# A change to a kernel

A Trainium2 kernel in raw Bass. Each change is traced through the code before it is run; then its result is given, and at the end why.

## The inputs

From the reference program:

~~~python
kernel_name = 'mk_gnn_resnorm_d2_gnn_r32_baa2d3'
~~~

The reference program's inputs, by name, type and shape:

~~~text
x: float32 [3125, 128]
src: int32 [100000]
dst: int32 [100000]
edge_attr_16: float32 [100000, 16]
edge_attr_16_n2: float32 [100000, 16]
L0_gnn_Wq: float32 [128, 64]
L0_gnn_Wang_k: float32 [128, 16]
L0_gnn_Wlin_k: float32 [128, 64]
L0_gnn_W1k: float32 [16, 64]
L0_gnn_b1k: float32 [64]
L0_gnn_W2k: float32 [64, 64]
L0_gnn_Wang_v: float32 [128, 16]
L0_gnn_Wlin_v: float32 [128, 128]
L0_gnn_W1v: float32 [16, 64]
L0_gnn_b1v: float32 [64]
L0_gnn_W2v: float32 [64, 128]
L0_gnn_Wdot: float32 [8, 8]
L0_gnn_Wout: float32 [128, 128]
L1_gnn_W1: float32 [3, 128, 128]
L1_gnn_b1: float32 [3, 128]
L1_gnn_W2: float32 [3, 128, 128]
L1_gnn_b2: float32 [3, 128]
L1_gnn_gamma: float32 [3, 128]
L1_gnn_beta: float32 [3, 128]
~~~

## The kernel

This version passes the check below. Parts that the changes do not touch are left out, as marked.

~~~python
from contextlib import ExitStack
import concourse.bass as bass
from concourse import mybir
F32 = mybir.dt.float32
F16 = mybir.dt.float16
I32 = mybir.dt.int32
BF16 = mybir.dt.bfloat16
ALU = mybir.AluOpType
ACT = mybir.ActivationFunctionType
AX_X = mybir.AxisListType.X
def gnn(nc, x, src, dst, edge_attr, edge_sh, Wq, Wang_k, Wlin_k, W1k, b1k, W2k, Wang_v, Wlin_v, W1v, b1v, W2v,
        Wdot, Wout, L_W1, L_b1, L_W2, L_b2, L_gamma, L_beta, out):
    N, D = x.shape
    E = src.shape[0]
    A = edge_attr.shape[1]
    HID = W1k.shape[1]
    DK = W2k.shape[1]
    HD = Wdot.shape[0]
    H = DK // HD
    L = L_W1.shape[0]
    P = 125
    NB = N // P
    T = E // P
    G = 4
    GE = G * P
    IT = E // (2 * GE)
    CH = 16
    CG = -(-E // (GE * CH))
    CE = CG * GE
    CHH = CH * H
    CUT = 4
    DP = CH * CUT
    DE = CE // CUT
    DF = E // DE
    BUF = 10000
    PIECES = [(0, 4), (4, 7), (7, 10), (10, 13)]
    NC = E // GE
    JA = 2
# ... lines 39 to 42 left out
    SA = NCA + NWA - 1
    RB = NC + NB - 1
    SB = -(-RB // 16) * 16
    SK = (8, 4)
    QA, QB = SA // SK[0], SB // SK[1]
    PW = NB * WA
    GW = 500 // WA
    NPAIR = SA // 2
# ... lines 51 to 53 left out
    IDX = [(2, 50), (50, 100), (100, 150), (150, NC)]
    TERMS = 6
# ... lines 56 to 58 left out
    BIG = -1.0e30
    V1 = D // H + 1
    W = H * V1
# ... lines 62 to 64 left out
    with ctx:
# ... lines 66 to 73 left out
        pens = dram("pens", (3, CH * CE + 8), BF16)
# ... lines 75 to 79 left out
        ident = sb("ident", [128, 128])
# ... lines 81 to 99 left out
        Wout_sb = sb("Wout_sb", [D, D])
        LW1 = sb("LW1", [D, L, D])
        LW2 = sb("LW2", [D, L, D])
        Lvec = sb("Lvec", [D, 4, L])
# ... lines 104 to 120 left out
        idx_src = sb("idx_src", [P, NC * G], I32)
# ... lines 122 to 150 left out
        not_first = mark_mem[:, 0:CE // 2].bitcast(BF16)
        not_last = bufP[:, 0:CE]
        dst_pair = bufR[0:DP, 7850:7850 + DE + 1].bitcast(I32)
        dst_ends = sb("dst_ends", [DP, 2], I32)
        dst_ends_f = sb("dst_ends_f", [DP, 2])
        pen_rows = bufP[0:DP, 0:3 * DE].rearrange("p (w e) -> p w e", w=3)
# ... lines 157 to 196 left out
        bank = [ctx.enter_context(nc.psum_tensor(f"bank{i}", [128, 512], F32)) for i in range(8)]
        turned = bank[1][0:TERMS * A, :].bitcast(BF16)[:, 0:2 * G * PW_T].rearrange("p (r e) -> p r e", r=2 * G)
        srcR, dstR, hiA, dlA, okA = (bufA[0:QA, k * SK[0] * GA:(k + 1) * SK[0] * GA].rearrange("s (k e) -> s k e", k=SK[0]) for k in range(5))
        dstRB = alpha_em[0:QB, 0:SK[1] * GE].rearrange("s (k e) -> s k e", k=SK[1])
        startB = [alpha_em[0:QA, 2000:2000 + NCA], alpha_em[0:QB, 2000 + NCA:2000 + NCA + NC]]
        junk = alpha_em[0:QA, 2600:2600 + NCA]
        deg0, deg1 = (alpha_em[0:100, 3000 + k * 1000:4000 + k * 1000] for k in range(2))
        s_ident0, s_ident, s_iota, s_identb = (sem(n) for n in ("s_ident0", "s_ident", "s_iota", "s_identb"))
        s_zero, s_weights, s_node_weights, s_x_loaded, s_first_dst = (sem(n) for n in ("s_zero", "s_weights", "s_node_weights", "s_x_loaded", "s_first_dst"))
        s_chain, s_pad = sem("s_chain"), sem("s_pad")
        s_start, s_startB, s_steps, s_rows = (sem(n) for n in ("s_start", "s_startB", "s_steps", "s_rows"))
        s_rowsF, s_tabT, s_tab, s_walk_st, s_walk = (sem(n) for n in ("s_rowsF", "s_tabT", "s_tab", "s_walk_st", "s_walk"))
        s_keepr, s_keepT, s_goal = (sem(n) for n in ("s_keepr", "s_keepT", "s_goal"))
        s_deg0, s_degrees, s_degT, s_flagT, s_flag = (sem(n) for n in ("s_deg0", "s_degrees", "s_degT", "s_flagT", "s_flag"))
        s_wangT, s_wang, s_wparts, s_wst = (sem(n) for n in ("s_wangT", "s_wang", "s_wparts", "s_wst"))
        s_xnT, s_xn, s_qT, s_qTc, s_qn, s_qnc, s_qst = (sem(n) for n in ("s_xnT", "s_xn", "s_qT", "s_qTc", "s_qn", "s_qnc", "s_qst"))
        s_attributes, s_x_rows, s_values_st, s_dl, s_q_now = ([sem(f"{n}{q}") for q in range(2)] for n in ("s_attributes", "s_x_rows", "s_values_st", "s_dl", "s_q_now"))
        s_idx_x, s_idx0, s_idx = sem("s_idx_x"), sem("s_idx0"), sem("s_idx")
# ... lines 215 to 218 left out
        s_gated, s_values, s_k, s_qk, s_alpha = (sem(n) for n in ("s_gated", "s_values", "s_k", "s_qk", "s_alpha"))
        s_cnt0, s_marked, s_counted, s_taken, s_narrowed, s_dropped = (sem(n) for n in ("s_cnt0", "s_marked", "s_counted", "s_taken", "s_narrowed", "s_dropped"))
        s_adj_st, s_adj_res_st = ([sem(f"{n}{k}") for k in range(2)] for n in ("s_adj_st", "s_adj_res_st"))
        s_afree = sem("s_afree")
        s_dpair0, s_dpair, s_pen_rows, s_pen_st, s_pen, s_not_first, s_not_last = (sem(n) for n in ("s_dpair0", "s_dpair", "s_pen_rows", "s_pen_st", "s_pen", "s_not_first", "s_not_last"))
# ... lines 224 to 242 left out
        def within(g):
            return not isinstance(g, int) or g < NC
# ... lines 245 to 248 left out
        def by_row(a):
            return a.rearrange("p (r k j h) -> p k j r h", r=CH, k=CG, j=G)
# ... lines 251 to 253 left out
        NGRP = len(NG)
        assert len(NA) == NGRP
        LG = [(l, d) for l in range(L) for d in range(NGRP)]
# ... lines 257 to 262 stand in the diff
                sp.dma_start(first_dst[:, :], dst.rearrange("(o c e) -> o c e", o=1, e=GA)[:, :, 0]).then_inc(s_first_dst, 16)
            sp.wait_ge(s_deg0, 1)
            sp.dma_start(deg0.bitcast(I32), dst.rearrange("(p e) -> p e", p=100)).then_inc(s_degrees, 16)
            sp.dma_start(deg1.bitcast(I32)[0:99, :], dst[256:256 + 99000].rearrange("(p e) -> p e", p=99)).then_inc(s_degrees, 16)
# ... lines 267 to 282 stand in the diff
                     (b1c[HID:, :], b1v.rearrange("(a b) -> a b", b=1)),
                     (Wang_sb[:, 0, :], Wang_k), (Wang_sb[:, 1, :], Wang_v)]
# ... lines 285 to 295 stand in the diff
                    for w, tab in enumerate((c_i[k], w_i[k])):
                        sp.dma_start(walk_dram[k, w, 0:SK[k] * q].rearrange("(k q) -> q k", k=SK[k]), tab[:, :]).then_inc(s_walk_st, 16)
                sp.wait_ge(s_walk_st, 64)
# ... lines 299 to 309 stand in the diff
            sp.wait_ge(s_pen_rows, 1)
            with nc.allow_non_contiguous_dma(reason="a single value behind the rows"):
                sp.dma_start(pens[:, 0:DP * DE].rearrange("w (p e) -> p w e", e=DE), pen_rows).then_inc(s_pen_st, 16)
                sp.dma_start(pens[0:1, DP * DE:DP * DE + 1], pen_rows[DP - 1:DP, 1, 0:1]).then_inc(s_pen_st, 16)
            sp.wait_ge(s_qnc, len(range(0, NB, 8)) + 1)
            sp.dma_start(q_table.rearrange("b p c -> p b c"), q_rows).then_inc(s_qst, 16)
            sp.wait_ge(s_dl_rows, 1)
            sp.dma_start(local_dst.rearrange("(k q) (j p) -> q k j p", k=SK[1], j=G), dl_rows).then_inc(s_dl_st, 16)
# ... lines 318 to 321 left out
            def one(view, i):
                return view[bass.ds(i, 1)] if not isinstance(i, int) else view[i:i + 1]
            def load_dl(i, q):
                sp.dma_start(dl[:, q, :], one(dl_v, i)[0, q].partition_broadcast(128)).then_inc(s_dl[q], 16)
# ... lines 326 to 346 left out
            def load_es(i, q):
                sp.dma_start(es[:, q, 0, :, :], one(ea_v, i)[0, q]).then_inc(s_attributes[q], 16)
                sp.dma_start(es[:, q, 1, :, :], one(sh_v, i)[0, q]).then_inc(s_attributes[q], 16)
            def store(i, q):
                sp.wait_ge(s_values, done(2 * i + q))
                sp.sem_inc(s_pad, 1)
                sp.dma_start(one(v_v, i)[0, q], vo_rows[:, q, :]).then_inc(s_values_st[q], 16)
# ... lines 354 to 361 left out
            sp.wait_ge(s_qst, 16)
            sp.wait_ge(s_pen_st, 32)
            for r in range(CH):
                sp.dma_start(pen[r * H:(r + 1) * H, :], pens[0, r * CE:r * CE + CE + 1].partition_broadcast(H)).then_inc(s_pen, 16)
# ... lines 366 to 386 left out
            def slot(i, q, pairs):
# ... lines 388 to 392 left out
                for m, k, seen in pairs:
# ... lines 394 to 410 left out
            for k in range(2):
                sp.wait_ge(s_adj_st[k], 16 * NPAIR + 16)
                sp.wait_ge(s_adj_res_st[k], 16)
            with sp.If(over_sp["reg"]):
                for k in range(2):
                    sp.wait_ge(s_adj_res_st[k], 16 * NPAIR + 16)
                sp.sem_inc(s_pad, 1)
            sp.sem_inc(s_afree, 1)
            with sp.Fori(IT, SB // 2 - 1) as i:
                for q in range(2):
                    next_block(q, 2 * i + q)
# ... lines 422 to 427 stand in the diff
                for u in range(0, NV, 2):
                    c = sp.value_load(walkB[0:1, 0, bass.ds(NV * i + u, 1)], min_val=0, max_val=NC - 1)
                    sp.wait_ge(s_weighted, NV * i + u + 1)
# ... lines 431 to 438 left out
            for n, (l, d) in enumerate(LG):
# ... lines 440 to 442 left out
                elif n == 0:
                    sp.wait_ge(s_summed, SB + 4)
# ... lines 445 to 450 left out
            for k, (g, m) in enumerate(NG):
# ... lines 452 to 456 left out
        def _(pool):
            pool.memset(ident[:, :], 0.0).then_inc(s_ident0, 1)
            pool.wait_ge(s_ident0, 1)
            pool.affine_select(out=ident[:, :], in_=ident[:, :], compare_op=ALU.not_equal, fill=1.0, base=0,
# ... lines 461 to 464 left out
            for k, q in enumerate((QA, QB)):
                pool.iota(step_i[k][:, :], pattern=[[q, SK[k]]], base=0, channel_multiplier=1).then_inc(s_iota, 1)
            pool.iota(chunk_i[:, :], pattern=[[1, NCA]], base=0, channel_multiplier=0).then_inc(s_iota, 1)
            pool.iota(dummy_i[:, :], pattern=[[0, SA // DUMMY], [1, DUMMY]], base=NWA, channel_multiplier=0).then_inc(s_iota, 1)
            pool.wait_ge(s_steps, 1)
            for rws, table, ci, n, e in ((dstRB, dst, c_i[1], SK[1], GE), (dstR, dst, c_i[0], SK[0], GA), (srcR, src, c_i[0], SK[0], GA)):
# ... lines 471 to 477 stand in the diff
                for j in range(G):
                    pool.indirect_dma_start(xg[:, q * G + j, :], None, x,
                                            bass.IndirectOffsetOnAxis(ap=idx_slot[:, q, j:j + 1], axis=0)).then_inc(s_x_rows[q], 16)
# ... lines 481 to 504 left out
            for g in range(NC - 4, NC - 2):
# ... lines 506 to 509 left out
            with pool.Fori(0, SB // NV) as i:
                for u in range(NV):
                    c = pool.value_load(walkB[0:1, 0, bass.ds(NV * i + u, 1)], min_val=0, max_val=NC - 1)
                    pool.wait_ge(s_product, NV * i + u + 1)
                    pool.wait_ge(s_values_ld[u], 16 * i + 16)
                    e = alpha_em[:, bass.ds(c * (G * H), G * H)].rearrange("p (j h) -> p j h", j=G)
                    pool.tensor_tensor(gs[:, u % 4, :, :].rearrange("p j (h v) -> p j h v", h=H),
                                       v_ring[0:P, u, :].rearrange("p (j h v) -> p j h v", j=G, h=H),
                                       e.unsqueeze(3).to_broadcast([P, G, H, V1]), ALU.mult).then_inc(s_weighted, 1)
        @block.scalar
# ... lines 520 to 525 stand in the diff
                act.wait_ge(s_xnT, k + 1)
                act.copy(fT[:, g * P:(g + m) * P], bank[k % 2][:, 0:m * P]).then_inc(s_xn, 1)
            for k, (g, m) in enumerate(NG):
                act.wait_ge(s_qT, k + 1)
                act.copy(h1T[0:DK, g * P:(g + m) * P], bank[2 + k % 2][0:DK, 0:m * P]).then_inc(s_qTc, 1)
            def index_x(i, q, g):
                act.wait_ge(s_turned, two_ago(g))
                act.copy(idx_slot[:, q, :], idx_src[:, bass.ds(g * G, G)]).then_inc(s_idx_x, 1)
            act.wait_ge(s_idx0, 16)
            index_x(0, 0, 0)
            index_x(0, 1, 1)
            def copies(g, q):
                act.wait_ge(s_turned, done(g))
                act.wait_ge(s_gated, two_ago(g))
                act.copy(xT[:, q, :], bank[0][:, 0:GE]).then_inc(s_xTc, 1)
# ... lines 541 to 551 left out
            def relu(g, q):
                act.wait_ge(s_hidden, done(g))
                act.wait_ge(s_edges, two_ago(g))
                act.activation(hidT[:, q, :], bank[1][:, 0:GE], ACT.Relu, bias=b1c[:, 0:1]).then_inc(s_hidc, 1)
# ... lines 556 to 582 left out
            def narrow(m, k, seen):
                act.wait_ge(s_taken, m + 3)
                act.wait_ge(s_adj_st[k], 32 * seen + 16)
                act.copy(cnt_bf[:, k, :, :], cnt[:, k, :, :]).then_inc(s_narrowed, 1)
            def slot(i, q, pairs):
# ... lines 588 to 595 left out
                for m, k, seen in pairs:
                    narrow(m, k, seen)
# ... lines 598 to 600 left out
                for m, k, seen in pairs:
# ... lines 602 to 609 left out
            act.wait_ge(s_idx, 16 * len(IDX))
# ... lines 611 to 626 left out
            for m, k, seen in one_pair(IT - 1, 1):
                narrow(m, k, seen)
                puts(m, k)
            for q in range(2):
# ... lines 631 to 639 stand in the diff
                         bank[1][:, 0:GE].rearrange("c (j p) -> c j p", j=G)).then_inc(s_ala, 1)
            def weights(a, b):
                for k in range(a, b):
                    if k % 2 == 1:
                        act.wait_ge(s_eT, k + 1)
                        act.copy(by_row(alpha_em)[:, k], bank[5][0:P, :].rearrange("p (j r h) -> p j r h", j=G, r=CH)).then_inc(s_eTa, 1)
            for n, (a, b) in enumerate(PIECES):
                act.wait_ge(s_sub, n + 1)
                act.activation(al[:, a * GE:b * GE], al[:, a * GE:b * GE], ACT.Exp).then_inc(s_exp, 1)
# ... lines 649 to 651 left out
            with act.Fori(0, SB // NV) as i:
                for u in range(1, NV, 2):
                    c = act.value_load(walkB[0:1, 0, bass.ds(NV * i + u, 1)], min_val=0, max_val=NC - 1)
# ... lines 655 to 660 left out
            for k, (g, m) in enumerate(NG):
                act.wait_ge(s_nfT, k + 1)
                act.copy(fT[:, g * P:(g + m) * P], bank[k % 2][:, 0:m * P]).then_inc(s_nfc, 1)
            def roots(n0):
                for k, (g, m) in enumerate(NG):
# ... lines 666 to 671 left out
            def split(n0, of, wait, also=None):
                for k in range(NGRP + 1):
                    if k < NGRP:
                        g, m = NG[k]
                        wait(k)
                        act.copy(parts[:, g:g + m, 0, :], of(k, g, m)).then_inc(s_high, 1)
# ... lines 678 to 685 left out
            for l in range(L):
                for k, (g, m) in enumerate(NG):
                    act.wait_ge(s_mlp1, l * NGRP + k + 1)
                    act.activation(h1T[:, g * P:(g + m) * P], bank[2 + k % 2][:, 0:m * P], ACT.Relu,
                                   bias=Lvec[:, 0, l:l + 1]).then_inc(s_mlp1c, 1)
                    act.wait_ge(s_mlp2, l * NGRP + k + 1)
                    act.activation(h2T[:, g * P:(g + m) * P], bank[4 + k % 2][:, 0:m * P], ACT.Relu,
                                   bias=Lvec[:, 1, l:l + 1]).then_inc(s_mlp2c, 1)
# ... lines 694 to 698 left out
        def _(pe):
# ... lines 700 to 707 left out
            pe.matmul(bank[4][0:QB, 0:NC], lhsT=ones[:, 0:QB], rhs=start_row[1][:, :], start=True, stop=True).then_inc(s_startB, 1)
            pe.wait_ge(s_degT, 1)
            pe.transpose(bank[6][0:1, 0:100], flag_col[:, :], ident[0:100, 0:100]).then_inc(s_flagT, 1)
            pe.wait_ge(s_weights, 16 * (11 + H))
            for w in range(2):
                mm = pe.transpose(bank[7][0:A, w * D:(w + 1) * D], Wang_sb[:, w, :], ident[:, :])
            mm.then_inc(s_wangT, 1)
            pe.wait_ge(s_x_loaded, 16)
            for k, (g, m) in enumerate(NG):
                if k >= 2:
                    pe.wait_ge(s_xn, k - 1)
                for b in range(m):
                    mm = pe.transpose(bank[k % 2][:, b * P:(b + 1) * P], x_nm[:, g + b, :], ident[0:P, 0:P])
                mm.then_inc(s_xnT, 1)
            for k, (g, m) in enumerate(NG):
# ... lines 723 to 728 left out
            for k, g in enumerate(range(0, NB, 8)):
                if k >= 1:
                    pe.wait_ge(s_qnc, k)
                for b in range(g, min(g + 8, NB)):
# ... lines 733 to 749 stand in the diff
            pe.wait_ge(s_keepr, 1)
            for h in range(2):
# ... lines 752 to 757 stand in the diff
                pe.wait_ge(s_xTc, one_ago(g))
                if not first:
                    pe.wait_ge(s_qk, g - 2)
# ... lines 761 to 765 left out
                for j in range(G):
                    mm = pe.transpose(bank[0][:, j * P:(j + 1) * P], xg[:, q * G + j, :], ident[0:P, 0:P])
                mm.then_inc(s_turned, 1)
            def features(q, g):
                pe.wait_ge(s_sTc, done(g))
                pe.wait_ge(s_gated, one_ago(g))
                for w in range(2):
                    pe.matmul(bank[2 + w][:, 0:GE], lhsT=W_st[:, 1 + w, :], rhs=sT[:, q, 1, :], start=True, stop=True)
                pe.wait_ge(s_hidc, one_ago(g))
                pe.matmul(bank[1][:, 0:GE], lhsT=W_st[:, 0, :], rhs=sT[:, q, 0, :], start=True, stop=True).then_inc(s_hidden, 1)
            def edges(q, g):
# ... lines 777 to 780 left out
                for j in range(G):
                    e = slice(j * P, (j + 1) * P)
                    pe.matmul(pair_bank(j // 2)[:, j % 2, 0:DK + D], lhsT=hidT[:, q, e], rhs=W2c[:, :], start=True, stop=True)
                    pe.matmul(pair_bank(j // 2)[:, j % 2, DK + D:], lhsT=yk[:, q, e], rhs=Wlk[:, :], start=True, stop=True)
                    mm = pe.matmul(bank[6][0:P, j * D:(j + 1) * D], lhsT=yv[:, q, e], rhs=Wlv[:, :], start=True, stop=True)
                mm.then_inc(s_edges, 1)
            def count(m, k):
                pe.wait_ge(s_marked, m + 1)
                pe.wait_ge(s_taken, m + 2)
                for t in range(2):
                    for j in range(JA):
                        mm = pe.matmul(bank[4][0:P, t * PW:(t + 1) * PW], lhsT=ohl[:, k, t, j, :], rhs=ohp[:, k, t, j, :],
                                       start=(j == 0), stop=(j == JA - 1))
                mm.then_inc(s_counted, 1)
            def q_edges(i, k, s, o=bank[0]):
                pe.wait_ge(s_ohT, done(s))
                pe.wait_ge(s_q_now[k], 16 * i + 16)
                for j in range(G):
                    for t in range(QP):
                        mm = pe.matmul(o[0:P, j * DK:(j + 1) * DK], lhsT=ohT[:, k, j * P:(j + 1) * P],
                                       rhs=q_now[0:P, k, t * DK:(t + 1) * DK], start=(t == 0), stop=(t == QP - 1))
                mm.then_inc(s_q_edges, 1)
            def slot(i, q, pairs):
                g = 2 * i + q
                if within(g + 1):
                    features(1 - q, g + 1)
                edges(q, g)
                m, k, seen = pairs[0]
# ... lines 809 to 821 stand in the diff
            for q in range(2):
                slot(0, q, two_pairs(q))
            with pe.Fori(1, TWO // 2) as i:
# ... lines 825 to 832 left out
            pe.wait_ge(s_hidc, done(NC - 1))
            with pe.Fori(IT, SB // 2) as i:
# ... lines 835 to 837 left out
            for k in range(CG):
# ... lines 839 to 841 left out
                for j in range(G):
                    mm = pe.transpose(bank[k % 2][:, j * P:(j + 1) * P], relaid[:, k, j].rearrange("p r h -> p (r h)"), ident[0:P, 0:P])
                mm.then_inc(s_alT, 1)
            pe.wait_ge(s_endsd, 1)
            for w in range(4):
                mm = pe.transpose(bank[2][0:1, w * CHH:(w + 1) * CHH], ends[:, w:w + 1], ident[:, :])
            mm.then_inc(s_endT, 1)
            pe.wait_ge(s_rowE, 1)
            for w in range(2):
                mm = pe.matmul(bank[3][:, w:w + 1], lhsT=row_c[:, w, :], rhs=ones[:, 0:1], start=True, stop=True)
            mm.then_inc(s_carT, 1)
            for n, (a, b) in enumerate(PIECES):
                pe.wait_ge(s_exp, n + 1)
                for k in range(a, b):
                    if k >= 2:
                        pe.wait_ge(s_eTa if k % 2 else s_eTc, k // 2)
                    for j in range(G):
                        mm = pe.transpose(bank[4 + k % 2][0:P, j * CHH:(j + 1) * CHH], al[:, k * GE + j:(k + 1) * GE:G], ident[:, :])
                    mm.then_inc(s_eT, 1)
            with pe.Fori(0, SB // 4) as i:
                for u in range(4):
# ... lines 863 to 866 left out
                    for j in range(G):
                        mm = pe.matmul(bank[u][0:P, 0:W], lhsT=oh[:, u, j, :], rhs=gs[:, u, j, :], start=(j == 0), stop=(j == G - 1))
                    mm.then_inc(s_product, 1)
            def out_rows(k):
# ... lines 871 to 874 left out
                for b in range(m):
                    mm = pe.matmul(bank[2 + k % 2][0:P, b * D:(b + 1) * D], lhsT=fT[:, (g + b) * P:(g + b + 1) * P], rhs=Wout_sb[:, :],
                                   start=True, stop=True)
                mm.then_inc(s_qn, 1)
            pe.wait_ge(s_node_weights, 16 * 7)
            for k, (g, m) in enumerate(NG):
# ... lines 881 to 883 left out
                for b in range(m):
                    mm = pe.transpose(bank[k % 2][:, b * P:(b + 1) * P], tmp[:, (g + b) * D:(g + b + 1) * D], ident[0:P, 0:P])
                mm.then_inc(s_nfT, 1)
# ... lines 887 to 891 left out
            def products(n, first, some=(0, NB)):
# ... lines 893 to 895 left out
                for b in range(*some):
                    for w in range(3):
                        mm = pe.matmul(o, lhsT=parts[:, b, w, :], rhs=cols[:, b], start=first and b == 0 and w == 0,
# ... lines 899 to 904 left out
            def mlp1(l, k):
# ... lines 906 to 909 left out
                pe.matmul(bank[2 + k % 2][:, 0:m * P], lhsT=LW1[:, l, :], rhs=fT[:, g * P:(g + m) * P], start=True, stop=True).then_inc(s_mlp1, 1)
            def mlp2(l, k):
# ... lines 912 to 915 left out
                pe.matmul(bank[4 + k % 2][:, 0:m * P], lhsT=LW2[:, l, :], rhs=h1T[:, g * P:(g + m) * P], start=True, stop=True).then_inc(s_mlp2, 1)
            def first_products(l, k):
# ... lines 918 to 924 left out
                mm = products(n, True, (g, g + m))
                if k == NGRP - 1:
                    mm.then_inc(s_main, 1)
            def x_turn(k):
# ... lines 929 to 932 left out
                for b in range(m):
                    mm = pe.transpose(bank[2 + k % 2][:, b * P:(b + 1) * P], x_nm[:, g + b, :], ident[0:P, 0:P])
                mm.then_inc(s_nfT, 1)
# ... lines 936 to 942 left out
            for l in range(L):
# ... lines 944 to 961 left out
                for k, (g, m) in enumerate(NG):
# ... lines 963 to 967 left out
                    for b in range(m):
                        mm = pe.transpose(bank[6 + k % 2][0:P, b * D:(b + 1) * D], fT[:, (g + b) * P:(g + b + 1) * P], ident[:, :])
                    mm.then_inc(s_backT, 1)
# ... lines 971 to 976 left out
        def _(dve):
            chain = [0]
            def link(ins):
                chain[0] += 1
                ins.then_inc(s_chain, 1)
                dve.wait_ge(s_chain, chain[0])
# ... lines 983 to 985 left out
            dve.sem_inc(s_taken, 2)
            dve.memset(dst_ends[:, :], -1)
            dve.memset(dst_pair, -1).then_inc(s_dpair0, 1)
# ... lines 989 to 1000 left out
            dve.wait_ge(s_first_dst, 16)
            C = 12582912.0
            def window(o, of, size, k):
                link(dve.tensor_scalar(o, of, (size - 1) / 2.0, 1.0 / size, ALU.subtract, ALU.mult))
                link(dve.tensor_scalar(o, o, C, None, ALU.add))
                link(dve.tensor_scalar(o, o, C, None, ALU.subtract))
            for k, (size, starts) in enumerate(((WA, first_dst[:, :]), (P, first_dst[:, 0:NCA:NCA // NC]))):
                window(start_row[k][:, :], starts, size, k)
                link(dve.tensor_tensor(start_row[k][:, :], start_row[k][:, :], chunk_i[:, 0:(NCA, NC)[k]], ALU.add))
# ... lines 1010 to 1012 left out
            link(dve.tensor_copy(startB[1], bank[4][0:QB, 0:NC]))
            for w, (q, size, last, n) in enumerate(((QA, WA, NWA + SA, NCA), (QB, P, NB - 1, NC))):
                link(dve.tensor_copy(step_f[w][:, :], step_i[w][:, :]))
                for k in range(SK[w]):
                    link(dve.tensor_scalar(junk[0:q, 1:n], startB[w][:, 1:n], step_f[w][:, k:k + 1], None, ALU.is_le))
                    link(dve.reduce_sum(c_f[w][:, k:k + 1], junk[0:q, 1:n], axis=AX_X))
                link(dve.tensor_tensor(w_f[w][:, :], step_f[w][:, :], c_f[w][:, :], ALU.subtract))
                link(dve.tensor_scalar(w_min[w][:, :], w_f[w][:, :], float(last), None, ALU.min))
                link(dve.tensor_scalar(wn_f[w][:, :], w_f[w][:, :], float(size), None, ALU.mult))
# ... lines 1022 to 1034 stand in the diff
            dve.sem_inc(s_degT, 1)
            dve.wait_ge(s_flagT, 1)
            link(dve.tensor_reduce(flag_f[:, 0:1], bank[6][0:1, 0:100], AX_X, ALU.max))
            link(dve.tensor_copy(flag_i[:, 0:1], flag_f[:, 0:1]))
            dve.sem_inc(s_flag, 1)
            dve.wait_ge(s_wang, 1)
            dve.wait_ge(s_weights, 16 * (11 + H))
# ... lines 1042 to 1047 left out
            dve.tensor_copy(ident_bf[:, :], ident[:, :]).then_inc(s_identb, 1)
            for k, g in enumerate(range(0, NB, 8)):
# ... lines 1050 to 1052 left out
            dve.wait_ge(s_qnc, len(range(0, NB, 8)))
            link(dve.memset(q_rows, 0.0))
            for t in range(QP):
                link(dve.tensor_copy(q_parts[:, :, t, :], qn))
# ... lines 1057 to 1062 stand in the diff
            link(dve.tensor_scalar(dl_rows, dstRB.rearrange("s k (p j) -> s k j p", j=G), -1.0, float(P), ALU.max, ALU.min))
            dve.sem_inc(s_dl_rows, 1)
            for k in range(SK[0]):
                link(dve.tensor_scalar(dlA[:, k, :], dstR[:, k, :].bitcast(I32), wn_f[0][:, k:k + 1], None, ALU.subtract))
            window(hiA, srcR.bitcast(I32), P, 0)
            link(dve.scalar_tensor_tensor(out=srcR, in0=hiA, scalar=-float(P), in1=srcR.bitcast(I32), op0=ALU.mult, op1=ALU.add))
            link(dve.tensor_scalar(okA, dlA, 0.0, None, ALU.is_ge))
            link(dve.scalar_tensor_tensor(out=okA, in0=dlA, scalar=float(WA), in1=okA, op0=ALU.is_lt, op1=ALU.mult))
            link(dve.scalar_tensor_tensor(out=dlA, in0=hiA, scalar=float(WA), in1=dlA, op0=ALU.mult, op1=ALU.add))
            link(dve.scalar_tensor_tensor(out=dlA, in0=dlA, scalar=1.0, in1=okA, op0=ALU.add, op1=ALU.mult))
            link(dve.tensor_scalar(dlA, dlA, 1.0, None, ALU.subtract))
# ... lines 1074 to 1083 stand in the diff
            dve.sem_inc(s_keepr, 1)
            link(dve.tensor_tensor(late_row[:, 0:SA - 1], walkA[:, 0:SA - 1], walkA[:, 1:SA], ALU.not_equal))
            link(dve.memset(late_row[:, SA - 1:SA], 1.0))
            link(dve.tensor_tensor(junk_row[:, :], walkA[:, :], dummy_i[:, :], ALU.subtract))
            link(dve.tensor_tensor(junk_row[:, :], junk_row[:, :], late_row[:, :], ALU.mult))
# ... lines 1089 to 1093 left out
            def gated(q, g):
# ... lines 1095 to 1097 left out
                dve.tensor_tensor(yk[:, q, :], xT[:, q, :], bank[2][:, 0:GE], ALU.mult)
                dve.tensor_tensor(yv[:, q, :], xT[:, q, :], bank[3][:, 0:GE], ALU.mult).then_inc(s_gated, 1)
            def keys(q, g, b):
                home = kt[:, bass.ds(g % RING, 1), 2 * b:2 * b + 2, :].rearrange("p o j k -> p (o j) k")
                dve.tensor_tensor(home, rad[:, q, 2 * b:2 * b + 2, 0:DK], pair_bank(b)[:, :, DK + D:], ALU.mult).then_inc(s_k, 1)
            def values(i, q):
                if not (isinstance(i, int) and i == 0):
                    dve.wait_ge(s_values_st[q], 16 * i)
                dve.tensor_tensor(vo[:, q, :, :].rearrange("p j (h v) -> p j h v", h=H)[:, :, :, 0:D // H],
                                  rad[:, q, :, DK:].rearrange("p j (h v) -> p j h v", h=H),
                                  bank[6][0:P, :].rearrange("p (j h v) -> p j h v", j=G, h=H), ALU.mult).then_inc(s_values, 1)
# ... lines 1109 to 1112 left out
            def chunk_of(s):
                return dve.value_load(walkB[0:1, 0, bass.ds(s, 1)], min_val=0, max_val=NC - 1)
            def scores(s, c, keys_made=None, of=bank[0]):
                dve.wait_ge(s_q_edges, done(s))
                dve.wait_ge(s_k, keys_made or 2 * s + 2)
                dve.tensor_tensor(qk[:, :, :], kt[:, bass.ds(c % RING, 1), :, :].rearrange("p o j k -> p (o j) k"),
                                  of[0:P, 0:G * DK].rearrange("p (j k) -> p j k", j=G), ALU.mult).then_inc(s_qk, 1)
                dve.wait_ge(s_qk, s + 1)
                dve.reduce_sum(part_alpha[:, :], qk[:, :, :].rearrange("p j (h k) -> p (j h) k", h=H), axis=AX_X).then_inc(s_reduced, 1)
            def add_scores(s, c):
                dve.wait_ge(s_reduced, s + 1)
                if not isinstance(s, int) or s >= 1:
                    dve.wait_ge(s_alpha, s)
                o = alpha_em[:, bass.ds(c * (G * H), G * H)]
                dve.tensor_tensor(o, o, part_alpha[:, :], ALU.add).then_inc(s_alpha, 1)
            def alpha(s, keys_made=None, of=bank[0]):
                c = chunk_of(s)
                scores(s, c, keys_made, of)
                add_scores(s, c)
            def mark(m, k):
                dve.wait_ge(s_counted, m + 1)
                for t in range(2):
                    for j in range(JA):
# ... lines 1136 to 1138 left out
            def take0(m, k):
                dve.wait_ge(s_counted, m + 3)
                dve.wait_ge(s_narrowed, m + 1)
                dve.wait_ge(s_taken, m + 2)
                dve.scalar_tensor_tensor(out=cnt[:, k, 0, :], in0=cnt[:, 1 - k, 1, :], scalar=keep[:, bass.ds(2 * m, 1)],
                                         in1=bank[4][0:P, 0:PW], op0=ALU.mult, op1=ALU.add).then_inc(s_half, 1)
            def take1(m, k):
                dve.wait_ge(s_half, m + 1)
                dve.scalar_tensor_tensor(out=cnt[:, k, 1, :], in0=cnt[:, k, 0, :], scalar=keep[:, bass.ds(2 * m + 1, 1)],
                                         in1=bank[4][0:P, PW:2 * PW], op0=ALU.mult, op1=ALU.add).then_inc(s_taken, 1)
            def drop(pairs):
                with dve.If(over):
                    for m, k, seen in pairs:
                        dve.wait_ge(s_narrowed, m + 3)
                        dve.wait_ge(s_taken, m + 3)
                        dve.wait_ge(s_adj_res_st[k], 32 * seen + 16)
# ... lines 1155 to 1159 left out
            dve.wait_ge(s_wst, 16 * TERMS)
# ... lines 1161 to 1163 left out
            dve.wait_ge(s_qst, 16)
# ... lines 1165 to 1169 left out
            def slot(i, q, pairs, before):
# ... lines 1171 to 1178 left out
                m, k, seen = pairs[0]
# ... lines 1180 to 1215 left out
            dve.wait_ge(s_alpha, SB)
# ... lines 1217 to 1219 left out
            dve.wait_ge(s_counted, NPAIR + 2)
            for a, b in PIECES:
                dve.tensor_copy(relaid[:, a:b].rearrange("p k j r h -> p (k j) r h"),
                                alpha_em.rearrange("p (r t h) -> p t r h", r=CH, h=H)[:, a * G:b * G]).then_inc(s_relaid, 1)
            for k in range(0, CG, 2):
                dve.wait_ge(s_alT, k + 1)
                dve.tensor_copy(al[:, k * GE:(k + 1) * GE].rearrange("c (p j) -> c j p", j=G),
                                bank[0][:, 0:GE].rearrange("c (j p) -> c j p", j=G)).then_inc(s_alc, 1)
            FIRST, LAST, INNER, LINK = range(4)
            dve.wait_ge(s_pen, 16 * CH)
# ... lines 1230 to 1236 left out
            dve.wait_ge(s_not_last, 16 * CH)
            dve.tensor_copy(ends[:, INNER:INNER + 1], not_last[:, 0:1])
            dve.tensor_copy(ends[:, LINK:LINK + 1], pen[:, CE:CE + 1]).then_inc(s_endsd, 1)
# ... lines 1240 to 1254 left out
            dve.wait_ge(s_not_first, 16 * CH)
# ... lines 1256 to 1262 left out
            def weights(a, b):
                for k in range(a, b):
                    if k % 2 == 0:
                        dve.wait_ge(s_eT, k + 1)
                        dve.tensor_copy(by_row(alpha_em)[:, k], bank[4][0:P, :].rearrange("p (j r h) -> p j r h", j=G, r=CH)).then_inc(s_eTc, 1)
# ... lines 1268 to 1423 left out
~~~

## The check

Each version is built for the chip and then run in the instruction-level simulator with its race detector on. The run must end, and the outputs must be finite and agree with the reference within bounds. A version can fail by a data race, a semaphore race, a deadlock, NaN or inf, wrong values, a read of memory that it has not written, or a refusal by the build. The simulator fills memory that was never written with NaN and refuses most reads of bytes that still belong to an earlier tile.

## Change 1, to the kernel above

~~~diff
--- before.py
+++ after.py
@@ -257,6 +257,8 @@
         def back_rows(k, g, m):
             return bank[6 + k % 2][0:P, 0:m * D].rearrange("p (b f) -> p b f", b=m)
         block = ctx.enter_context(nc.Block())
+        src_v = src.rearrange("(g p j) -> p g j", p=P, j=G)
+        rows_of = idx_src.rearrange("p (g j) -> p g j", j=G)
         @block.sync
         def _(sp):
             with nc.allow_non_contiguous_dma(reason="one value for each chunk"):
@@ -267,16 +269,6 @@
             sp.dma_start(deg1.bitcast(I32)[99:100, 0:E - 99256], dst[99256:E].rearrange("(p e) -> p e", p=1)).then_inc(s_degrees, 16)
             sp.dma_start(x_nm[:, :, :], x.rearrange("(b p) f -> p b f", p=P)).then_inc(s_x_loaded, 16)
             sp.wait_ge(s_zero, 1)
-            sp.wait_ge(s_dpair0, 1)
-            parts_of_rows = dst[0:DF * DE].rearrange("(p e) -> p e", e=DE)
-            whole_rows = dst[0:E // CE * CE].rearrange("(r e) -> r e", e=CE)
-            with nc.allow_non_contiguous_dma(reason="one value for each part of a row"):
-                sp.dma_start(dst_pair[0:DF, 1:DE + 1], parts_of_rows).then_inc(s_dpair, 16)
-                sp.dma_start(dst_pair[DF:DF + 1, 1:1 + E - DF * DE], dst[DF * DE:E].rearrange("(p e) -> p e", p=1)).then_inc(s_dpair, 16)
-                sp.dma_start(dst_pair[1:DF + 1, 0:1], parts_of_rows[:, DE - 1:DE]).then_inc(s_dpair, 16)
-                for u in range(CUT):
-                    sp.dma_start(dst_ends[u:DP - CUT:CUT, :], whole_rows[:, 0:CE:CE - 1]).then_inc(s_dpair, 16)
-                sp.dma_start(dst_ends[DP - CUT:DP, 0:1], dst[E // CE * CE:E // CE * CE + 1].partition_broadcast(CUT)).then_inc(s_dpair, 16)
             loads = [(Wq_sb[:, :], Wq), (Wlk[:, :], Wlin_k), (Wlv[:, :], Wlin_v),
                      (W_src[:, 0, 0:HID], W1k), (W_src[:, 0, HID:], W1v), (W2c[0:HID, 0:DK], W2k), (W2c[HID:, DK:], W2v),
                      (b1c[0:HID, :], b1k.rearrange("(a b) -> a b", b=1)),
@@ -285,11 +277,13 @@
             loads += [(Wdot_bd[h * HD:(h + 1) * HD, h * HD:(h + 1) * HD], Wdot) for h in range(H)]
             for a, b in loads:
                 sp.dma_start(a, b).then_inc(s_weights, 16)
-            src_v = src.rearrange("(g p j) -> p g j", p=P, j=G)
-            rows_of = idx_src.rearrange("p (g j) -> p g j", j=G)
-            sp.dma_start(rows_of[:, 0:2, :], src_v[:, 0:2, :]).then_inc(s_idx0, 16)
-            for a, b in IDX:
-                sp.dma_start(rows_of[:, a:b, :], src_v[:, a:b, :]).then_inc(s_idx, 16)
+            sp.wait_ge(s_dpair0, 1)
+            parts_of_rows = dst[0:DF * DE].rearrange("(p e) -> p e", e=DE)
+            whole_rows = dst[0:E // CE * CE].rearrange("(r e) -> r e", e=CE)
+            with nc.allow_non_contiguous_dma(reason="one value for each part of a row"):
+                sp.dma_start(dst_pair[0:DF, 1:DE + 1], parts_of_rows).then_inc(s_dpair, 16)
+                sp.dma_start(dst_pair[DF:DF + 1, 1:1 + E - DF * DE], dst[DF * DE:E].rearrange("(p e) -> p e", p=1)).then_inc(s_dpair, 16)
+                sp.dma_start(dst_pair[1:DF + 1, 0:1], parts_of_rows[:, DE - 1:DE]).then_inc(s_dpair, 16)
             sp.wait_ge(s_steps, 1)
             with nc.allow_non_contiguous_dma(reason="two numbers for each step"):
                 for k, q in enumerate((QA, QB)):
@@ -299,11 +293,8 @@
                 sp.dma_start(walkA[:, :], walk_dram[0, 1:2, :]).then_inc(s_walk, 16)
                 sp.dma_start(walkB[:, 0, :], walk_dram[1, 0:1, 0:SB]).then_inc(s_walk, 16)
                 sp.dma_start(walkB[:, 1, :], walk_dram[1, 1:2, 0:SB]).then_inc(s_walk, 16)
-                sp.dma_start(Wout_sb[:, :], Wout).then_inc(s_node_weights, 16)
-                sp.dma_start(LW1[:, :, :], L_W1.rearrange("l a b -> a l b")).then_inc(s_node_weights, 16)
-                sp.dma_start(LW2[:, :, :], L_W2.rearrange("l a b -> a l b")).then_inc(s_node_weights, 16)
-                for k, vec in enumerate((L_b1, L_b2, L_gamma, L_beta)):
-                    sp.dma_start(Lvec[:, k, :], vec.rearrange("l a -> a l")).then_inc(s_node_weights, 16)
+            for a, b in IDX[1:]:
+                sp.dma_start(rows_of[:, a:b, :], src_v[:, a:b, :]).then_inc(s_idx, 16)
             sp.wait_ge(s_wparts, 1)
             for t in range(TERMS):
                 sp.dma_start(W_st[t * A:(t + 1) * A, :, :], W_parts[:, W_PART[t], :, :]).then_inc(s_wst, 16)
@@ -422,6 +413,16 @@
                     next_row(i, q, 2 * i + q)
             sp.wait_ge(s_q_edges, one_ago(SB - 2))
             load_q(SB - 1, 1)
+            sp.wait_ge(s_taken, NPAIR + 2)
+            sp.wait_ge(s_alpha, SB - 1)
+            for r in range(CH):
+                sp.dma_start(not_first[r * H:(r + 1) * H, :], pens[1, r * CE:(r + 1) * CE].partition_broadcast(H)).then_inc(s_not_first, 16)
+            sp.dma_start(Wout_sb[:, :], Wout).then_inc(s_node_weights, 16)
+            sp.dma_start(LW1[:, :, :], L_W1.rearrange("l a b -> a l b")).then_inc(s_node_weights, 16)
+            sp.dma_start(LW2[:, :, :], L_W2.rearrange("l a b -> a l b")).then_inc(s_node_weights, 16)
+            with nc.allow_non_contiguous_dma(reason="a column for each layer"):
+                for k, vec in enumerate((L_b1, L_b2, L_gamma, L_beta)):
+                    sp.dma_start(Lvec[:, k, :], vec.rearrange("l a -> a l")).then_inc(s_node_weights, 16)
             over = over_sp["reg"]
             sp.wait_ge(s_sub, len(PIECES))
             with sp.Fori(0, SB // NV) as i:
@@ -471,7 +472,6 @@
                 for k in range(n):
                     pool.indirect_dma_start(rws[:, k, :].bitcast(I32), None, table.rearrange("(c e) -> c e", e=e),
                                             bass.IndirectOffsetOnAxis(ap=ci[:, k:k + 1], axis=0)).then_inc(s_rows, 16)
-            pool.wait_ge(s_qst, 16)
             def gather_x(q, g):
                 pool.wait_ge(s_idx_x, g + 1)
                 pool.sem_inc(s_pad, 1)
@@ -520,6 +520,15 @@
         def _(act):
             for s in (s_sTc, s_xTc, s_hidc, s_radc):
                 act.sem_inc(s, 2)
+            act.wait_ge(s_first_dst, 16)
+            act.dma_start(rows_of[:, 0:2, :], src_v[:, 0:2, :]).then_inc(s_idx0, 16)
+            act.dma_start(rows_of[:, IDX[0][0]:IDX[0][1], :], src_v[:, IDX[0][0]:IDX[0][1], :]).then_inc(s_idx, 16)
+            act.wait_ge(s_dpair0, 1)
+            whole_rows = dst[0:E // CE * CE].rearrange("(r e) -> r e", e=CE)
+            with nc.allow_non_contiguous_dma(reason="one value for each part of a row"):
+                for u in range(CUT):
+                    act.dma_start(dst_ends[u:DP - CUT:CUT, :], whole_rows[:, 0:CE:CE - 1]).then_inc(s_dpair, 16)
+                act.dma_start(dst_ends[DP - CUT:DP, 0:1], dst[E // CE * CE:E // CE * CE + 1].partition_broadcast(CUT)).then_inc(s_dpair, 16)
             act.wait_ge(s_wangT, 1)
             act.copy(W_src[:, 1:3, :], bank[7][0:A, 0:2 * D].rearrange("p (w f) -> p w f", w=2)).then_inc(s_wang, 1)
             for k, (g, m) in enumerate(NG):
@@ -631,9 +640,9 @@
                 act.wait_ge(s_values_st[q], 16 * IT)
             act.wait_ge(s_turned, done(NC - 1))
             act.wait_ge(s_taken, NPAIR + 2)
-            for tile, w, landed in ((not_last, 2, s_not_last), (not_first, 1, s_not_first)):
-                for r in range(CH):
-                    act.dma_start(tile[r * H:(r + 1) * H, :], pens[w, r * CE:(r + 1) * CE].partition_broadcast(H)).then_inc(landed, 16)
+            for r in range(CH):
+                act.wait_ge(s_alpha, NC + r + 1)
+                act.dma_start(not_last[r * H:(r + 1) * H, :], pens[2, r * CE:(r + 1) * CE].partition_broadcast(H)).then_inc(s_not_last, 16)
             for k in range(1, CG, 2):
                 act.wait_ge(s_alT, k + 1)
                 act.copy(al[:, k * GE:(k + 1) * GE].rearrange("c (p j) -> c j p", j=G),
@@ -733,17 +742,17 @@
                     mm = pe.matmul(bank[4][0:P, (b - g) * DK:(b - g + 1) * DK], lhsT=h1T[0:DK, b * P:(b + 1) * P],
                                    rhs=Wdot_bd[:, :], start=True, stop=True)
                 mm.then_inc(s_qn, 1)
-            pe.wait_ge(s_wst, 16 * TERMS)
-            pe.wait_ge(s_identb, 1)
             n = 0
             for tab, q, js in ((dlA, QA, JA), (srcR, QA, JA), (dstRB, QB, G)):
                 pe.wait_ge(s_rowsF, 1 if q == QA else 2)
-                for k in range(SK[q == QB]):
+                for k in range(0, SK[q == QB], 2):
                     if n >= 2:
                         pe.wait_ge(s_tab, n - 1)
-                    for j in range(js):
-                        edges_j = slice(j * P, (j + 1) * P) if js == JA else slice(j, GE, G)
-                        mm = pe.transpose(bank[6 + n % 2][0:P, j * q:(j + 1) * q], tab[:, k, edges_j], ident[0:q, 0:q])
+                    for t in range(2):
+                        for j in range(js):
+                            edges_j = slice(j * P, (j + 1) * P) if js == JA else slice(j, GE, G)
+                            at = (t * js + j) * q
+                            mm = pe.transpose(bank[6 + n % 2][0:P, at:at + q], tab[:, k + t, edges_j], ident[0:q, 0:q])
                     mm.then_inc(s_tabT, 1)
                     n += 1
             pe.wait_ge(s_tab, n)
@@ -752,6 +761,8 @@
                 mm = pe.matmul(bank[6 + h][0:P, 0:SA // 2], lhsT=ones[:, 0:P], rhs=keep_row[:, h * (SA // 2):(h + 1) * (SA // 2)], start=True, stop=True)
             mm.then_inc(s_keepT, 1)
             pe.wait_ge(s_goal, 1)
+            pe.wait_ge(s_wst, 16 * TERMS)
+            pe.wait_ge(s_identb, 1)
             def turn(i, q, g, first=False):
                 pe.wait_ge(s_x_rows[q], 16 * G * i + 16 * G)
                 pe.wait_ge(s_part3, g + 1)
@@ -809,13 +820,13 @@
                 count(m, k)
                 if within(g + 2):
                     turn(i + 1, q, g + 2, isinstance(g, int) and g == 0)
-                for m, k, seen in pairs[1:]:
-                    count(m, k)
                 if within(g + 2):
                     pe.wait_ge(s_xTc, done(g + 2))
                 else:
                     pe.wait_ge(s_qk, g)
                 q_edges(i, q, g)
+                for m, k, seen in pairs[1:]:
+                    count(m, k)
             turn(0, 0, 0, True)
             features(0, 0)
             turn(0, 1, 1, True)
@@ -1022,13 +1033,6 @@
                 link(dve.tensor_copy(c_i[w][:, :], c_f[w][:, :]))
                 link(dve.tensor_copy(w_i[w][:, :], w_min[w][:, :]))
             dve.sem_inc(s_steps, 1)
-            dve.wait_ge(s_dpair, 16 * (4 + CUT))
-            link(dve.tensor_copy(dst_ends_f[:, :], dst_ends[:, :]))
-            dve.tensor_tensor(pen_rows[:, 0, :], dst_pair[:, 1:DE + 1], dst_pair[:, 0:DE], ALU.not_equal)
-            for w in range(2):
-                link(dve.tensor_scalar(pen_rows[:, 1 + w, :], dst_pair[:, 1:DE + 1], dst_ends_f[:, w:w + 1], BIG, ALU.not_equal, ALU.mult))
-            link(dve.tensor_scalar(pen_rows[:, 0, :], pen_rows[:, 0, :], BIG, None, ALU.mult))
-            dve.sem_inc(s_pen_rows, 1)
             dve.wait_ge(s_degrees, 48)
             link(dve.tensor_tensor(deg0, deg0.bitcast(I32), deg1.bitcast(I32), ALU.is_equal))
             link(dve.tensor_reduce(flag_col[:, :], deg0, AX_X, ALU.max))
@@ -1057,6 +1061,13 @@
                 if t < QP - 1:
                     link(dve.tensor_tensor(qn, qn, q_parts[:, :, t, :], ALU.subtract))
             dve.sem_inc(s_qnc, 1)
+            dve.wait_ge(s_dpair, 16 * (4 + CUT))
+            link(dve.tensor_copy(dst_ends_f[:, :], dst_ends[:, :]))
+            dve.tensor_tensor(pen_rows[:, 0, :], dst_pair[:, 1:DE + 1], dst_pair[:, 0:DE], ALU.not_equal)
+            for w in range(2):
+                link(dve.tensor_scalar(pen_rows[:, 1 + w, :], dst_pair[:, 1:DE + 1], dst_ends_f[:, w:w + 1], BIG, ALU.not_equal, ALU.mult))
+            link(dve.tensor_scalar(pen_rows[:, 0, :], pen_rows[:, 0, :], BIG, None, ALU.mult))
+            dve.sem_inc(s_pen_rows, 1)
             dve.wait_ge(s_rows, 16 * (2 * SK[0] + SK[1]))
             for k in range(SK[1]):
                 link(dve.tensor_scalar(dstRB[:, k, :], dstRB[:, k, :].bitcast(I32), wn_f[1][:, k:k + 1], None, ALU.subtract))
@@ -1074,10 +1085,10 @@
             dve.sem_inc(s_rowsF, 2)
             n = 0
             for tab, q, js in ((pairA, QA, JA), (loA, QA, JA), (dstB, QB, G)):
-                for k in range(SK[q == QB]):
+                for k in range(0, SK[q == QB], 2):
                     dve.wait_ge(s_tabT, n + 1)
-                    dve.tensor_copy(tab[:, k * q:(k + 1) * q, :].rearrange("p s j -> p j s"),
-                                    bank[6 + n % 2][0:P, 0:js * q].rearrange("p (j s) -> p j s", j=js)).then_inc(s_tab, 1)
+                    dve.tensor_copy(tab[:, k * q:(k + 2) * q, :].rearrange("p (t s) j -> p t j s", t=2),
+                                    bank[6 + n % 2][0:P, 0:2 * js * q].rearrange("p (t j s) -> p t j s", t=2, j=js)).then_inc(s_tab, 1)
                     n += 1
             dve.wait_ge(s_walk, 48)
             link(dve.tensor_tensor(keep_row[:, 1:SA], walkA[:, 1:SA], walkA[:, 0:SA - 1], ALU.is_equal))
~~~

### Trace

1. Inventory, in diff order.
- `src_v` and `rows_of` are lifted to block level.
- SP: the `dst_pair` loads move behind the weight loads. The `dst_ends` loads, the two-chunk index load (`s_idx0`) and `IDX[0]` leave SP. `IDX[1:]` follows the walk loads.
- SP: the seven `s_node_weights` loads move behind the score loop, together with `not_first`.
- Pool: `pool.wait_ge(s_qst, 16)` is removed.
- ACT: it now issues the index start, `IDX[0]` and the `dst_ends` loads. The `not_last` loads are each gated by `s_alpha`.
- PE: table transposes go two steps to a bank (6 and 7). The `s_wst` and `s_identb` waits move down. In `slot`, `q_edges` goes before the second count.
- DVE: the `pen_rows` block moves behind the q tables, and table copies take two steps at a time.

2. Do the counts on split semaphores still add up? For `s_dpair`, SP gives 3 and ACT gives CUT + 1 = 5, total 8, and the wait is `16 * (4 + CUT)` = 128. For `s_idx`, ACT gives 1 and SP gives 3, and `act.wait_ge(s_idx, 16 * len(IDX))` needs 64. `s_idx0` has one load, `s_node_weights` seven, and `s_not_first` and `s_not_last` sixteen each. Every printed wait asks for the full total, so completion order across queues cannot satisfy one early. Under the Trainium skill's DMA page only the full count proves landing, and that is what is asked.

3. Are the ACT loads ordered with the memsets? `dve.memset(dst_ends[:, :], -1)` precedes the memset of `dst_pair` that raises `s_dpair0`. DVE is a strict FIFO, and SP relied on this same increment. ACT has its own `act.wait_ge(s_dpair0, 1)`, so the new issuer carries the needed wait.

4. Can the start hang? SP issues the weights, waits `s_dpair0` (raised at DVE's start), issues `dst_pair`, then waits `s_steps`. DVE raises `s_steps` without needing `s_dpair`. DVE goes on through degrees, weights and q, then `s_dpair`, whose loads are issued by then. SP waits `s_wparts` (before the q section on DVE), then `s_pen_rows`, then the last `s_qnc`. DVE needs none of SP's later stores to reach `s_pen_rows`. No cycle is printed.

5. Does moving the `pen_rows` block expose an alias? `dst_pair` sits in `bufR` columns 7850 to 9475 (DE = 6500/4 = 1625). Formerly DVE read it before writing `qn` and `q_rows`. If those shared the columns, the load would now race. Their definitions are left out. `pen_rows` itself cannot share with `q_rows`: its store was formerly in flight while DVE wrote `q_rows`, with no printed wait between. This stays an unseen risk.

6. Sizes. `deg0` is `[100, 1000]`, so E = 100000, NC = 200, CG = 13, CE = 6500. `x` is [3125, 128], so N = 3125 and NB = 25. Bounds follow from passing code: `count` writes 2·PW columns, so NB·WA ≤ 256. The keep matmul writes SA/2 columns, so SA ≤ 1024. With an E/250 chunk count of 400 and about N/WA windows, N/WA ≤ 625.

7. Does a pair of table steps fit one bank? For QA, the tables have 2·2·QA columns. QA ≤ 128 because `tab` has QA partitions, so at most 512, which fits exactly. For QB, 2·4·QB ≤ 512 needs QB ≤ 64, that is SB ≤ 256 and NB ≤ 57. NB ≥ 58 would force WA ≤ 4 and over 1800 windows, against the bound of 625. QB is thus 56 for NB from 10 to 25, giving 448 columns.

8. Table handshake. Groups: 4 + 4 + 2 = 10. PE group n writes bank 6 + n%2 after `s_tab` ≥ n − 1, meaning copy n − 2 is done. n = 2 waits 1, n = 5 waits 4, n = 9 waits 8. DVE waits `s_tabT` n + 1. The final `pe.wait_ge(s_tab, n)` asks 10 of 10. The address `(t * js + j) * q` matches `"p (t j s)"`, and the destination `(t s) j -> t j s` places step k + t at row t·q + s. Three free dims are also used by the `by_row` copy. Banks 6 and 7 were last read by the flag reduction and by `s_wang`, both before `s_rowsF`. Any hidden wait asking the old count of 20 would hang. None is printed.

9. PE waits `s_wst` and `s_identb` now come after `s_goal`. The section between uses `ident`, `ones`, table data and `keep_row` only. The first `W_st` reads are in `turn` or `features`, called afterwards. DVE waits `s_wst` on its own.

10. `slot` on PE: order is count(m0), turn(g+2), wait `s_xTc`, q_edges(g), count(m1). Could ACT need count(m1) before copying xT for g+2? `narrow` waits `s_taken` m + 3. After its loop ACT still runs `one_pair(IT - 1, 1)`, so ACT handles pairs one slot late, and its narrow in slot g concerns counts already issued in slot g − 1. `copies(g+2)` also needs gated(g). PE passed that at the head of the slot, since `features(1 - q, g + 1)` waits `one_ago(g + 1)`. The remaining inputs are `s_ohT`, whose producer is left out, and `s_q_now`. A cycle would need one of them behind take(m1) on DVE, and no printed line shows that. Bank 4 reuse is still held by `s_taken` m + 2, while bank 0 keeps its turn and q_edges order.

11. ACT waits `s_alpha` up to NC + 16 = 216. `s_alpha` starts at 0 and ends at SB, which is 224 for NB 10 to 25. NB of 9 or less would give 208 and a hang. The wait group `k >= 2` over four-block groups only suggests NB above 8, but the shape of `x` gives NB = 25. By then ACT owes nothing printed to the score steps, so they advance alone.

12. `not_first` over `mark_mem`: the old guards were `s_taken` and `s_turned`, plus value stores. SP has `s_taken` NPAIR + 2, and `s_alpha` SB − 1 covers every turn through `q_edges` on PE. It had already waited for both `s_adj_st`. The old load did not wait for all scores, so `ohT` is not in those bytes. SP itself waited `s_pen_st`, so `pens` is written. The last `load_q` precedes the `s_alpha` wait, and no circular wait arises.

13. Node weights have separate `sb` tensors, and PE waits 112 before its first use. The column-wise `Lvec` loads are still inside the non-contiguous permission. `Wout` and the rearranged `L_W1` keep a contiguous last dim.

14. The removed Pool wait: what did it guard? `gather_x` still waits `s_idx_x`, and its index comes after `s_idx0` and the ACT copies. If `xg` shared bytes with `q_rows`, the gather would race the q store. The definition of `xg` is left out. DVE and SP keep their own `s_qst` waits.

15. Weighing: no printed line yields a certain failure. The riskiest new accesses are Pool's earlier gathers and the late read of `dst_pair`, both depending on hidden layout. A hidden `s_tab` count or DVE slot order comes next. The riskiest visible access is the paired table write into banks 6 and 7, closed by `pe.wait_ge(s_tab, n - 1)` and the 512-column bound. The forecast is a pass, with a data race as the main alternative.

Verdict before the run: it passes the check (chance of passing: 72 in 100).

### Result

The version passed the check. It also gave the right result on a Trainium2 chip.

## Why change 1 passed

A near version failed with a data race:

~~~text
RaceCondition: Single-core race (core 0)
WRITE(dst_ends) without proper synchronization with prior op WRITE(dst_ends) which is DVE instruction #1, but this WRITE is only synchronized with DVE instructions through #0. The current op is SDMA packets on HWDGE queue of Activation (qActDynamicHW) engines 0,1,2,3,4,5,6,7,8,9,10,11,12,13,14 (#2 on engine 0).
Prior Instruction I-8260 : DVE Memset out=[dt.int32@dst_ends_set:[[2, 64], [1, 2]]] mode=Const constant=4294967295 
[cut]
~~~

From that version to this one:

~~~diff
--- before.py
+++ after.py
@@ -524,4 +524,5 @@
             act.dma_start(rows_of[:, 0:2, :], src_v[:, 0:2, :]).then_inc(s_idx0, 16)
             act.dma_start(rows_of[:, IDX[0][0]:IDX[0][1], :], src_v[:, IDX[0][0]:IDX[0][1], :]).then_inc(s_idx, 16)
+            act.wait_ge(s_dpair0, 1)
             whole_rows = dst[0:E // CE * CE].rearrange("(r e) -> r e", e=CE)
             with nc.allow_non_contiguous_dma(reason="one value for each part of a row"):
~~~

The place that could most easily have broken is the moved load of `dst_ends`. DVE fills the tile with `dve.memset(dst_ends[:, :], -1)`, which carries no increment. The next instruction, `dve.memset(dst_pair, -1).then_inc(s_dpair0, 1)`, raises `s_dpair0`. DVE is in order, so a wait on that increment also covers the earlier memset.

In the passing kernel SP issued these loads behind `sp.wait_ge(s_dpair0, 1)`. The change gives them to ACT, where SP's wait orders nothing. `act.wait_ge(s_first_dst, 16)` proves only that an SP load has landed. The line that holds is `act.wait_ge(s_dpair0, 1)`.

The near version differs by that one line. Its message names the [64, 2] DVE Memset of `dst_ends` and a write from `qActDynamicHW` on engines 0 to 14. Fifteen engines match `dst_ends[u:DP - CUT:CUT, :]`: 60/4 = 15 partitions. With the order open, the memset could put -1 over landed values; that effect on a chip is not run.

The rule comes from the message and the code: the queue that issues a DMA must itself be ordered behind the earlier write of its destination. On the reading side `dve.wait_ge(s_dpair, 16 * (4 + CUT))` asks 128, which is 3 SP and 5 ACT loads.

The trace in hindsight. The forecast was right. Step 3 decided it, with step 2 for the counts: it names the unsignalled memset, the FIFO order and ACT's own wait. 

Steps 4, 5, 8, 10, 12 and 14 lean partly on left-out lines; step 7's QB of 56 and step 11's SB of 224 hold only for NB of 10 to 25. The pass settles for this build that no old `s_tab` count of 20 hangs, that SB reaches the 216 asked by ACT, that `q_edges` before the second count makes no cycle, and that the checker finds no race from the later `dst_pair` read or the removed Pool wait. Step 15 ranks those hidden layouts as riskiest and does not name the `dst_ends` handover there.

To carry over. When a DMA load moves to another issuing engine, list the waits that stood before it on the old queue and check that the new queue is itself ordered by each one that guards the load's own source or destination, above all the wait covering a memset of the destination that signals only through a later instruction.
